# A change to a kernel

A Trainium2 kernel in raw Bass. Each change is traced through the code before it is run; then its result is given, and at the end why.

## The inputs

From the reference program:

~~~python
kernel_name = 'mk_prb_d4_jaxref_r8_b8c64a'
~~~

The reference program's inputs, by name, type and shape:

~~~text
L0_attn_x: float32 [16, 256, 128]
L0_attn_norm_weight: float32 [128]
L0_attn_Wk: float32 [64, 128]
L0_attn_Wv: float32 [128, 128]
L0_attn_Wq: float32 [64, 128]
L0_attn_eta: float32 [64]
L0_attn_Wout: float32 [128, 128]
L0_ffn_W1: float32 [512, 128]
L0_ffn_b1: float32 [512]
L0_ffn_W2: float32 [128, 512]
L0_ffn_b2: float32 [128]
L1_attn_norm_g: float32 [128]
L1_attn_norm_b: float32 [128]
L1_attn_qw: float32 [128, 128]
L1_attn_kw: float32 [128, 128]
L1_attn_vw: float32 [128, 128]
L1_attn_ow: float32 [128, 128]
L1_attn_ob: float32 [128]
L1_attn_ffn_norm_g: float32 [128]
L1_attn_ffn_norm_b: float32 [128]
L1_attn_w1: float32 [256, 128]
L1_attn_b1: float32 [256]
L1_attn_w2: float32 [128, 256]
L1_attn_b2: float32 [128]
L1_ffn_gate_w: float32 [128, 4]
L1_ffn_gate_b: float32 [4]
L1_ffn_dp_w1: float32 [128, 64]
L1_ffn_dp_b1: float32 [64]
L1_ffn_dp_w2: float32 [64, 1]
L1_ffn_dp_b2: float32 [1]
L1_ffn_ew1: float32 [4, 128, 256]
L1_ffn_eb1: float32 [4, 256]
L1_ffn_ew2: float32 [4, 256, 128]
L1_ffn_eb2: float32 [4, 128]
L2_attn_mem_W: float32 [128, 128]
L2_attn_mem_b: float32 [128]
L2_attn_P: float32 [10, 128]
L2_attn_Wi: float32 [128, 128]
L2_attn_bi: float32 [128]
L2_attn_Wl1: float32 [128, 128]
L2_attn_bl1: float32 [128]
L2_attn_Wl2: float32 [128, 128]
L2_attn_bl2: float32 [128]
L2_attn_Wo: float32 [128, 128]
L2_attn_bo: float32 [128]
L2_attn_fgate: float32 [1]
L2_attn_lrate: float32 [1]
L2_attn_Wg: float32 [128, 256]
L2_attn_bg: float32 [128]
L2_attn_W1: float32 [512, 128]
L2_attn_b1: float32 [512]
L2_attn_W2: float32 [128, 512]
L2_attn_b2: float32 [128]
L2_attn_g1: float32 [128]
L2_attn_be1: float32 [128]
L2_attn_g2: float32 [128]
L2_attn_be2: float32 [128]
L2_attn_g3: float32 [128]
L2_attn_be3: float32 [128]
L2_ffn_gate: float32 [128, 8]
L2_ffn_W1: float32 [8, 128, 512]
L2_ffn_b1: float32 [8, 512]
L2_ffn_W2: float32 [8, 512, 128]
L2_ffn_b2: float32 [8, 128]
L2_ffn_Ws1: float32 [128, 512]
L2_ffn_bs1: float32 [512]
L2_ffn_Ws2: float32 [512, 128]
L2_ffn_bs2: float32 [128]
L3_attn_w_qkv: float32 [384, 128]
L3_attn_b_qkv: float32 [384]
L3_attn_w_out: float32 [128, 128]
L3_attn_b_out: float32 [128]
L3_ffn_w1: float32 [8, 128, 512]
L3_ffn_b1: float32 [8, 512]
L3_ffn_w2: float32 [8, 512, 128]
L3_ffn_b2: float32 [8, 128]
L3_ffn_gate_w: float32 [128, 8]
L3_ffn_gate_b: float32 [8]
~~~

## The kernel

This version passes the check below. Parts that the changes do not touch are left out, as marked.

~~~python
import itertools
from collections import namedtuple
from contextlib import ExitStack
import numpy as np
import concourse.bass as bass
from concourse import mybir
ALU = mybir.AluOpType
ACT = mybir.ActivationFunctionType
F32 = mybir.dt.float32
I32 = mybir.dt.int32
BF16 = mybir.dt.bfloat16
AX = mybir.AxisListType.X
T = 4096
NB, S = 16, 256
TW = 512
NT = T // TW
# ... lines 17 to 23 left out
WEIGHTS = [
    ("wi", 128), ("wl1", 128), ("wl2", 128), ("memT", 128), ("wo2", 128), ("wg", 256),
    ("w21", 512), ("w22", 512), ("ws1", 512), ("ws2", 512), ("pT", 10),
    ("qkv", 384), ("w3o", 128), ("b2r", 128),
]
BIASES = [
# ... lines 30 to 35 left out
    ("bqkv", 3), ("bo3", 1), ("m3b1", 32), ("gb3", 8), ("bv3", 128),
]
CONSTS = [
    ("gin", 8), ("ident", 128), ("gout", 8), ("one", 128), ("mean", 128), ("blk", 128), ("hid", 16),
# ... lines 40 to 54 left out
def constants():
# ... lines 56 to 60 left out
    c["blk"] = (p[:, None] // C == p[None, :] // C)
# ... lines 62 to 100 left out
        self.sem, self.base = sem, base
# ... lines 102 to 104 left out
def program(nc, xT, early, wts, bia, con, m1, m2, m3, outT):
    with ExitStack() as ctx:
# ... lines 107 to 126 left out
        BIG = [sb(f"big{i}", [128, T]) for i in range(4)] + [KE[:, 0, :], KE[:, 1, :]]
# ... lines 128 to 132 left out
        TMP = sb("tmp", [128, 9, TW])
        G3T = sb("g3", [128, 768])
        SM = sb("sm", [128, 680])
        PS = ctx.enter_context(nc.psum_tensor("ps", [128, 8, 512], F32))
        def W(n, a=0, b=None):
            if n in EAT:
                o, w = EAT[n]
                return MW[:, 2048 + o + a:2048 + o + (w if b is None else b)]
            o, w = WAT[n]
            return WT[:, o + a:o + (w if b is None else b)]
        def B(n, a=0, b=None):
            o, w = BAT[n]
            return BI[:, o + a:o + (w if b is None else b)]
        def K(n, a=0, b=None):
            if n in EAT:
                return W(n, a, b)
            o, w = CAT[n]
            return CO[:, o + a:o + (w if b is None else b)]
# ... lines 151 to 159 left out
        def mm(e, out, lhsT, rhs, start=True, stop=True):
            return e.matmul(out, lhsT, rhs, start=start, stop=stop)
# ... lines 162 to 164 left out
        def act(e, out, in_, f, scale=1.0, bias=None, **kw):
            if f == ACT.Copy:
                return e.activation(out, in_, f, scale=scale, **kw)
            return e.activation(out, in_, f, bias=0.0 if bias is None else bias,
                                scale=scale, **kw)
# ... lines 170 to 183 left out
        def sl(t):
            return slice(t * TW, (t + 1) * TW)
# ... lines 186 to 212 left out
        VT, X, XN, XR, KB, EK, Q, U8 = BIG
# ... lines 214 to 249 left out
        def ln_act(e, q):
            act(e, rooted[:, q.i:q.i + 1], K(q.eps), ACT.Sqrt)
            for s in range(NT + 3):
# ... lines 253 to 258 left out
                if 0 < s <= NT:
                    t = s - 1
                    e.wait_ge(ln_cols, NT * q.i + t + 1)
                    act(e, rst(t), PS[:, 2 + t % 2, 0:4], ACT.Sqrt, bias=K(q.eps)).then_inc(ln_sqrt, 1)
                if s > 2 and q.be is not None:
                    t = s - 3
                    e.wait_ge(ln_norm, NT * q.i + t + 1)
                    act(e, q.dst[:, sl(t)], q.dst[:, sl(t)], ACT.Identity, bias=B(q.be)).then_inc(ln_beta, 1)
# ... lines 267 to 317 left out
        def first_norm_act(e):
            e.wait_ge(n0_eps, 1)
            for s in range(NT + 1):
# ... lines 321 to 325 left out
                if s > 0:
                    t = s - 1
                    e.wait_ge(ln_cols, t + 1)
                    act(e, rst2(t)[:, 0:4], PS[:, 2 + t % 2, 0:4], ACT.Sqrt, bias=K("eps5")).then_inc(n0_sqrt, 1)
                    act(e, rst2(t)[:, 4:8], PS[:, 2 + t % 2, 0:4], ACT.Sqrt, scale=1.0 + 1e-6, bias=eps11).then_inc(n0_sqrt, 1)
                if s in (4, 5):
                    e.wait_ge(s_e, 16)
                    act(e, TMP[:, 3 + s, :], W("f1" if s == 4 else "f2"), ACT.Abs, accum_out=qs[:, s - 4:s - 3]).then_inc(tq_sum, 1)
# ... lines 334 to 357 left out
        def quant_round_dve(e, dn, n, j):
            ts(e, W(n), W(n), qs[:, 4 + j:5 + j], 1.0, MU, MN).then_inc(dv, 1); e.wait_ge(dv, dn.up())
            ts(e, W(n), W(n), -1.0, RND, MX, AD).then_inc(dv, 1); e.wait_ge(dv, dn.up())
            ts(e, W(n), W(n), -RND, None, AD).then_inc(dv, 1); dn.up()
# ... lines 362 to 382 left out
        def ffn_act(e, h0, t0, nh, func, b1, a=0, b=NT):
            for g in range(a * nh, b * nh):
                e.wait_ge(ff_h, h0 + g + 1)
                act(e, TMP[:, g % 4, :], PS[:, g % 3, :], func, bias=b1(g % nh)).then_inc(ff_act, 1)
        def ffn_dve(e, t0, x0, bias, dst, a, b=None, tiles=range(NT)):
            for t in tiles:
                e.wait_ge(ff_o, t0 + t + 1)
                stt(e, dst[:, sl(t)], PS[:, 4 + t % 2, :], bias, a[:, sl(t)], AD, AD).then_inc(ff_fin, 1)
# ... lines 391 to 398 left out
        def kqv_pe(e):
            for t in range(NT):
                if t > 1:
                    e.wait_ge(*kq_kphi(t - 1))
                mm(e, PS[:, t % 2, :], W("wk"), XR[:, sl(t)]).then_inc(kq_k.sem, 1)
                if t > 1:
                    e.wait_ge(*kq_qphi(t - 1))
                mm(e, PS[:, 2 + t % 2, :], W("wq"), XR[:, sl(t)]).then_inc(kq_q.sem, 1)
                if t > 1:
                    e.wait_ge(*kq_vc(t - 1))
                mm(e, PS[:, 4 + t % 2, :], W("wv"), XR[:, sl(t)]).then_inc(kq_v.sem, 1)
# ... lines 410 to 469 left out
        def chunk_pe(e, c):
# ... lines 471 to 477 left out
            mm(e, PS[:, 6, 0:128], cv(XR, c), W("wv"))
# ... lines 479 to 482 left out
        def spread_pe(e, g):
# ... lines 484 to 486 left out
            mm(e, PS[:, 7, 0:128], K("blk"), E2.rearrange("p k c s -> p (k c s)")).then_inc(tb_rep.sem, 1)
        def squares_pe(e, g):
            e.wait_ge(*tb_e5(g + 1))
            mm(e, PS[:, 7, :], K("blk"), E5.rearrange("p c t s -> p (c t s)")).then_inc(tb_vv.sem, 1)
        def first_pe(e):
            for g in range(NC + 2):
                for c in chunks(g)[:1]:
                    chunk_pe(e, c)
                if g < NC:
# ... lines 496 to 498 left out
                    mm(e, PS[:, g % 3, :], W("f1", 128 * j, 128 * j + 128), BIG[2][:, sl(t)]).then_inc(f0_h.sem, 1)
                if g > 1:
# ... lines 501 to 504 left out
                    p = mm(e, PS[:, 3 + t % 2, :], W("f2", 128 * j, 128 * j + 128), HID[:, (g - 2) % 4, :], start=(j == 0), stop=(j == 3))
# ... lines 506 to 513 left out
        def first_act(e):
            for g in range(NC):
                e.wait_ge(*f0_h(g + 1))
                act(e, HID[:, g % 4, :], PS[:, g % 3, :], ACT.Relu, bias=B("f1b", g % 4, g % 4 + 1)).then_inc(f0_act.sem, 1)
                for c in chunks(g):
                    e.wait_ge(*tb_tok(c + 1))
                    act(e, VTOK[:, c, :], PS[:, 6, 0:128], ACT.Identity, accum_out=VS[:, c:c + 1]).then_inc(tb_tokc.sem, 1)
                    act(e, EKT[:, c, :], PS[:, 6, 128:192], ACT.Identity, accum_out=EKS[:, c:c + 1]).then_inc(tb_tokc.sem, 1)
# ... lines 522 to 690 left out
        def scan_pe(e):
            cross_pe(e, 1)
            for c in range(NC):
                if c:
# ... lines 695 to 714 left out
                    mm(e, PS[:, 7, 0:96], K("blk"), exA, start=True, stop=False)
                    e.wait_ge(*sc_ex(c))
                    mm(e, PS[:, 7, 0:96].rearrange("p (j x) -> p j x", x=12)[:, :, 0:9], K("blk"), ex, start=False, stop=True).then_inc(sc_exp.sem, 1)
# ... lines 718 to 733 left out
        def scan_act(e):
            for c in range(NC):
                if c:
# ... lines 737 to 744 left out
                    for a in range(5):
                        scaled_act(e, a)
                        if a == 2:
                            e.wait_ge(*sc_dd(c))
                            act(e, exA[:, 0:92:13], one8r, ACT.Identity, scale=x10[:, 9:10]).then_inc(sc_dg.sem, 1)
                    scaled_weights_act(e, c)
                for t in range(C):
                    e.wait_ge(*sc_z(8 * c + t + 1))
                    a = act(e, Wst[:, t:t + 1], zv, ACT.Sqrt, scale=-1.0, bias=D[:, t, 9:10] if t else None)
# ... lines 754 to 762 left out
                    act(e, Pv, Wst[:, t:t + 1], ACT.Sqrt, scale=D[:, t, t:t + 1], bias=A_[:, 0, 0:1]).then_inc(sc_r.sem, 1)
# ... lines 764 to 771 left out
        def scaled_weights_act(e, c):
# ... lines 773 to 775 left out
            act(e, wcr, wc, ACT.Identity, scale=rR).then_inc(sc_vwr.sem, 1)
            e.wait_ge(*sc_vw(c))
            act(e, vwr, vw, ACT.Identity, scale=rR).then_inc(sc_vwr.sem, 1)
        def scaled_act(e, a):
            act(e, Mst[:, a, :], Mst[:, a, :], ACT.Identity, scale=Rc[:, a:a + 1]).then_inc(sc_scl.sem, 1)
# ... lines 781 to 891 left out
        def cross_dve(e, c, hf):
            if hf == 0:
                e.wait_ge(*sc_cross(c))
            tt(e, XMK[c % 2][:, 256 * hf:256 * hf + 256].rearrange("p (k n) -> p k n", k=2), PS[:, 0, 256 * hf:256 * hf + 256].rearrange("p (k n) -> p k n", k=2),
               K("blk").rearrange("p (k n) -> p k n", k=1).broadcast_to((128, 2, 128)), MU).then_inc(sc_xm.sem, 1)
# ... lines 897 to 955 left out
        def mo_pe(e):
            for s in range(NA + 2):
# ... lines 958 to 970 left out
                if 0 < s <= NA:
# ... lines 972 to 975 left out
                    mm(e, PS[:, 2 + a % 2, 0:128], TMP[:, a % 2, 0:128], W("wout")).then_inc(mo_fold.sem, 1)
# ... lines 977 to 1004 left out
        def gnorm_dev_act(e, i):
            e.wait_ge(gn_var, i + 1)
            act(e, gsc[:, 0:16], gsc[:, 0:16], ACT.Sqrt, bias=K("eps5")).then_inc(gn_sd, 1)
        def gnorm_rows_act(e, i, src, dst, rows):
            e.wait_ge(gn_ab, i + 1)
            for n in rows:
                act(e, dst[:, n * S:(n + 1) * S], src[:, n * S:(n + 1) * S], ACT.Identity,
                    scale=gsc[:, n:n + 1], bias=gsc[:, 16 + n:17 + n])
# ... lines 1013 to 1045 left out
        def qk_pe(e):
            for s in range(NU + 2):
                if s < NU:
# ... lines 1049 to 1051 left out
                    mm(e, PS[:, s % 3, :], W("k1" if s % 2 else "q1"), XG[:, sl(s // 2)]).then_inc(qk_ps.sem, 1)
# ... lines 1053 to 1112 left out
        def ret_vk_pe(e, n):
# ... lines 1114 to 1116 left out
            mm(e, PS[:, 4, 0:128], XG[:, c0:c0 + 128], W("v1"))
            mm(e, PS[:, 4, 128:256], XG[:, c0 + 128:c0 + 256], W("v1"))
# ... lines 1119 to 1123 left out
        def ret_out_pe(e, n):
# ... lines 1125 to 1127 left out
            mm(e, PS[:, 7, 0:256], W("o1"), YT[n % 2]).then_inc(re_o.sem, 1)
# ... lines 1129 to 1173 left out
        def ret_km_act(e, n):
# ... lines 1175 to 1177 left out
            for r in range(4):
                act(e, KM[i][:, r, :], KF[:, c0:c0 + S], ACT.Identity, scale=K("rm", r, r + 1)).then_inc(re_km.sem, 1)
# ... lines 1180 to 1209 left out
        def ret_sbd_dve(e, n):
# ... lines 1211 to 1213 left out
            tt(e, SBD[n % 2], PS[:, 4, 384:512], K("blk"), MU).then_inc(re_sbd.sem, 1)
# ... lines 1215 to 1245 left out
        def logits_dve(e, dn, i, n, bias, dst, bank=0):
            e.wait_ge(lg_ps, i)
            if bias is None:
                cp(e, dst[:, 0:32 * n], PS[:, bank, 0:32 * n]).then_inc(dv, 1); e.wait_ge(dv, dn.up())
            else:
                tt(e, r3(dst, n), r3(PS[:, bank, :], n),
                   bias.rearrange("p (b e) -> p b e", b=1).broadcast_to((128, 32, n)), AD).then_inc(dv, 1)
# ... lines 1253 to 1269 left out
        def gate1_hidden_pe(e, s):
            if s > 1:
                e.wait_ge(g1_act, s - 1)
            mm(e, PS[0:64, 1 + s % 2, :], W("dw1"), XN1[:, sl(s)]).then_inc(g1_h, 1)
        def gate1_ent_pe(e, t):
            e.wait_ge(g1_act, t + 1)
            for j in range(4):
                p = mm(e, PS[:, 7, 4 * t + j:4 * t + j + 1], TMP[0:64, t % 3, 128 * j:128 * j + 128], W("dw2")[0:64, :])
            p.then_inc(g1_ent, 1)
        def gate1_logits_pe(e, blocks):
            for k in blocks:
                p = mm(e, PS[:, 3, 4 * k:4 * k + 4], XN1[:, 128 * k:128 * k + 128], W("gw1"))
# ... lines 1282 to 1304 left out
        def gate1_hidden_act(e, t):
# ... lines 1306 to 1308 left out
            act(e, TMP[0:64, t % 3, :], PS[0:64, 1 + t % 2, :], ACT.Relu, bias=B("db1")[0:64, :]).then_inc(g1_act, 1)
# ... lines 1310 to 1317 left out
        def norm2_act(e):
# ... lines 1319 to 1323 left out
            act(e, ab, ab, ACT.Ln, bias=K("one")[:, 0:1]).then_inc(g1_ln, 1)
# ... lines 1325 to 1409 left out
        def de_act_(e):
            for u in range(DU):
# ... lines 1412 to 1416 left out
                for j in range(2):
                    g = 2 * u + j
                    e.wait_ge(*de_h(g + 1))
                    act(e, TMP[:, g % 4, :], PS[:, g % 3, :], ACT.Relu, bias=B("eb1", 2 * x + j, 2 * x + j + 1)).then_inc(de_act.sem, 1)
# ... lines 1421 to 1441 left out
        XN, XT, X1, H1, H2, KN, DG = BIG[1], BIG[2], BIG[3], BIG[4], BIG[5], BIG[6], BIG[7]
# ... lines 1443 to 1447 left out
        def xturn_pe(e, i, norm, banks, w):
            for f in range(FILLS):
# ... lines 1450 to 1455 left out
                for k in range(k0, k1):
                    p = mm(e, PS[:, banks[f % 3], 136 * (k - k0):136 * (k - k0) + 136], XN[:, 128 * k:128 * k + 128], w)
# ... lines 1458 to 1629 left out
        def tails_pe(e):
            e.wait_ge(xt_cv, 5)
            e.wait_ge(xt_ca, 6)
            for q_ in range(4):
                for j in range(4):
                    n0 = 256 * (4 * q_ + j) + 96
                    p = tr(e, PS[0:32, 3 + q_, 128 * j:128 * j + 128], XN[:, n0:n0 + 32])
# ... lines 1637 to 1641 left out
        def win_pe(e):
            for s in range(32 + 3):
                if s < 32:
# ... lines 1645 to 1647 left out
                    mm(e, PS[:, s % 3, 0:nk], XN[:, q0:q0 + 128], XN[:, q0 + 128 - nk:q0 + 128]).then_inc(wn_s.sem, 1)
# ... lines 1649 to 1669 left out
        def win_act(e):
            for s in range(32 + 2):
                if s < 32:
                    sc_ = TMP[:, s % 6, 0:wk(s)]
                    e.wait_ge(*wn_neg(s + 1))
                    act(e, sc_, sc_, ACT.Exp, bias=wm[:, s:s + 1], accum_out=wz[:, s:s + 1]).then_inc(wn_exp.sem, 1)
# ... lines 1676 to 1681 left out
        def win_dve(e, dn):
            e.wait_ge(*tk_tc(1))
            e.wait_ge(*tk_bc(1))
            for s in range(32 + 3):
# ... lines 1686 to 1706 left out
                if s > 2:
# ... lines 1708 to 1710 left out
                    tt(e, X1[:, q0:q0 + 128], PS[:, 3 + k % 3, 256:384], XN[:, q0:q0 + 128], AD).then_inc(wn_x.sem, 1)
# ... lines 1712 to 1718 left out
        def kun(u):
            return (XN[:, sl(u)], KN[:, sl(u)], TW) if u < NT else (W("pT"), pkn, 10)
# ... lines 1721 to 1780 left out
        def mem_pe(e):
            for s in range(NT + 4):
                if s <= NT:
# ... lines 1784 to 1786 left out
                    mm(e, PS[:, s % 2, 0:n], W("wi"), kn_).then_inc(me_kp.sem, 1)
                if 0 < s <= NT + 1:
# ... lines 1789 to 1793 left out
                    mm(e, PS[:, 2 + u % 2, 0:n], W("wl1"), TMP[:, u % 6, 0:n]).then_inc(me_h1.sem, 1)
                if 1 < s <= NT + 2:
# ... lines 1796 to 1800 left out
                    mm(e, PS[:, 4 + u % 2, 0:n], W("wl2"), TMP[:, 6 + u % 3, 0:n]).then_inc(me_h2.sem, 1)
                if s > 2:
# ... lines 1803 to 1807 left out
                    mm(e, PS[:, 6 + u % 2, 0:n], W("memT"), h2).then_inc(me_pr.sem, 1)
        def mem_act(e):
            for s in range(NT + 3):
                if s <= NT:
# ... lines 1812 to 1815 left out
                    act(e, TMP[:, s % 6, 0:n], PS[:, s % 2, 0:n], ACT.Identity, bias=B("bi")).then_inc(me_kpc.sem, 1)
                if 0 < s <= NT + 1:
# ... lines 1818 to 1822 left out
                    act(e, TMP[:, 6 + u % 3, 0:n], PS[:, 2 + u % 2, 0:n], ACT.Silu, bias=B("bl1")).then_inc(me_h1c.sem, 1)
                if s > 1:
# ... lines 1825 to 1827 left out
                    act(e, h2, PS[:, 4 + u % 2, 0:n], ACT.Silu, bias=B("bl2")).then_inc(me_h2c.sem, 1)
# ... lines 1829 to 1866 left out
        def grad_dve(e, dn):
# ... lines 1868 to 1871 left out
            stt(e, wnew, W("memT"), gsx[:, 1:2], wnew, MU, AD).then_inc(gr_new.sem, 1)
# ... lines 1873 to 1877 left out
        def gate_pe(e):
            e.wait_ge(*gr_new(1))
            for s in range(NT + 2):
# ... lines 1881 to 1884 left out
                if 0 < s <= NT:
# ... lines 1886 to 1889 left out
                    mm(e, PS[:, 2 + t % 2, :], W("wo2"), TMP[:, t % 3, :]).then_inc(mg_o.sem, 1)
                if s > 1:
# ... lines 1892 to 1895 left out
                    mm(e, PS[:, 4 + t % 2, :], W("wg", 0, 128), X1[:, sl(t)], stop=False)
                    mm(e, PS[:, 4 + t % 2, :], W("wg", 128, 256), MO[:, sl(t)], start=False).then_inc(mg_g.sem, 1)
        def gate_act(e):
            for s in range(NT + 2):
                if s < NT:
# ... lines 1901 to 1903 left out
                    act(e, TMP[:, s % 3, :], PS[:, s % 2, :], ACT.Identity, bias=B("memb")).then_inc(mg_mc.sem, 1)
                if 0 < s <= NT:
                    t = s - 1
                    e.wait_ge(*mg_o(t + 1))
                    act(e, MO[:, sl(t)], PS[:, 2 + t % 2, :], ACT.Identity, bias=B("bo2")).then_inc(mg_oc.sem, 1)
                if s > 1:
# ... lines 1910 to 1913 left out
                    act(e, TMP[:, 3 + t % 3, :], PS[:, 4 + t % 2, :], ACT.Sigmoid, bias=B("bg")).then_inc(mg_gc.sem, 1)
# ... lines 1915 to 1972 left out
                        e.wait_ge(*ex_act(g - 2))
                    mm(e, PS[:, g % 3, :], MW[:, 512 * x + 128 * j:512 * x + 128 * j + 128], TMP[:, 4 + x % 2, :]).then_inc(ex_h.sem, 1)
                    if j == 1 and x + 1 < 8:
                        ex_turn_pe(e, x + 1)
                    if j == 3 and x:
                        ex_back_pe(e, x - 1)
                if g > 1:
                    x, j = (g - 2) // 4, (g - 2) % 4
                    e.wait_ge(*ex_act(g - 1))
                    if j == 0 and x > 1:
                        e.wait_ge(*ex_y(x - 1))
                    p = mm(e, PS[:, 4 + x % 2, :], MW[:, 4096 + 512 * x + 128 * j:4096 + 512 * x + 128 * j + 128],
                           TMP[:, (g - 2) % 4, :], start=(j == 0), stop=(j == 3))
                    if j == 3:
                        p.then_inc(ex_o.sem, 1)
            ex_back_pe(e, 7)
        def routed_pe(e):
            e.wait_ge(s_a, 16)
            for k in range(8):
                if k > 1:
                    e.wait_ge(*ex_add(k - 1))
                quad(e, PS[:, 6 + k % 2, :], lambda q: BIG[6][:, 512 * k + 128 * q:512 * k + 128 * q + 128]).then_inc(ex_at.sem, 1)
        def ex_copy_act(e, x):
            e.wait_ge(*ex_t(x + 1))
            act(e, TMP[:, 4 + x % 2, :], PS[:, 3, :], ACT.Copy).then_inc(ex_xc.sem, 1)
        def ex_out_act(e, x):
            e.wait_ge(*ex_o(x + 1))
            if x > 1:
                e.wait_ge(*ex_b(x - 1))
            act(e, TMP[:, 6 + x % 2, :], PS[:, 4 + x % 2, :], ACT.Identity, bias=B("m2b2", x, x + 1)).then_inc(ex_y.sem, 1)
        def experts_act(e):
            ex_copy_act(e, 0)
            for g in range(32):
                x, j = g // 4, g % 4
                e.wait_ge(*ex_h(g + 1))
                act(e, TMP[:, g % 4, :], PS[:, g % 3, :], ACT.Gelu_apprx_tanh,
                    bias=B("m2b1", g, g + 1)).then_inc(ex_act.sem, 1)
                if j == 1:
                    if x:
                        ex_out_act(e, x - 1)
                    if x + 1 < 8:
                        ex_copy_act(e, x + 1)
            ex_out_act(e, 7)
        def experts_dve(e):
            for x in range(8):
                e.wait_ge(*ex_b(x + 1))
                for q in range(4):
                    ts(e, YO[x][:, 128 * q:128 * q + 128], PS[:, 6 + x % 2, 128 * q:128 * q + 128],
                       gx(x)[:, 136 * q + 128 + x:136 * q + 129 + x], None, MU).then_inc(ex_ts.sem, 1)
        def routed_dve(e):
            for k in range(8):
                e.wait_ge(*ex_at(k + 1))
                tt(e, X1_[:, sl(k)], X1_[:, sl(k)], PS[:, 6 + k % 2, :], AD).then_inc(ex_add.sem, 1)
        def experts_pool(e):
            e.wait_ge(s_z, 16)
            for x in range(8):
                if x:
                    e.wait_ge(s_s[x - 1], 64)
                e.wait_ge(*ex_ts(4 * x + 4))
                for q in range(4):
                    c = 4 * x + q
                    e.indirect_dma_start(d_acc, bass.IndirectOffsetOnAxis(ap=IX[:, c:c + 1], axis=0),
                                         YO[x][:, 128 * q:128 * q + 128], None, compute_op=AD).then_inc(s_s[x], 16)
        def experts_sp(e):
            e.wait_ge(s_s[7], 64)
            e.dma_start(BIG[6][:, :].rearrange("p (b d) -> p b d", b=32),
                        d_acc.rearrange("(b p) d -> p b d", p=128)).then_inc(s_a, 16)
        t1_ix, t1_cnt = signals("vector", 1, 1)
        t1_tot, = signals("tensor", 1)
        XU = BIG[5]
        XU3 = XU[:, :].rearrange("p (b d) -> p b d", b=32)
        m32 = small(32)
        SCR = BIG[7][:, 3072:4096]
        nt, e1, e2 = SCR[:, 0:8], SCR[:, 8:16], SCR[:, 16:24]
        expf, oh, ohT = SCR[:, 32:72], SCR[:, 80:400].rearrange("p (i e) -> p i e", e=8), SCR[:, 400:440]
        b1t = SCR[:, 440:600].rearrange("p (i j) -> p i j", j=4)
        EXI, IXP = SCR[:, 600:640].bitcast(I32), IX
        def top1_pe(e):
            xturn_pe(e, 1, LN3, (4, 5, 6), GOUT)
            e.wait_ge(*t1_cnt(1))
            mm(e, PS[:, 1, 0:8], K("one"), cnt8).then_inc(t1_tot.sem, 1)
            prefix_pe(e, 1, R[0])
        def top1_act(e):
            xturn_act(e, 1, (4, 5, 6), XU, R[0], 0, 128)
            softmax_act(e, 2, 8)
        def top1_dve(e, dn):
            xturn_dve(e, 1, (4, 5, 6), XU, R[0], 0, 128)
            tt(e, r3(R[0], 8), r3(R[0], 8), b32(B("gb3")), AD).then_inc(dv, 1); e.wait_ge(dv, dn.up())
            softmax_dve(e, dn, 2, 8)
            m, p3 = m32, r3(R[0], 8)
            red(e, m, p3, MX).then_inc(dv, 1); e.wait_ge(dv, dn.up())
            tt(e, p3, p3, bc(m, 8), ALU.is_equal).then_inc(dv, 1); e.wait_ge(dv, dn.up())
            tt(e, p3, p3, K("desc").rearrange("p (b e) -> p b e", b=1).broadcast_to((128, 32, 8)), MU).then_inc(dv, 1)
            e.wait_ge(dv, dn.up())
            red(e, m, p3, MX).then_inc(dv, 1); e.wait_ge(dv, dn.up())
            tt(e, p3, p3, bc(m, 8), ALU.is_equal).then_inc(tk_in, 1); e.wait_ge(tk_in, 1)
            red(e, cnt8, R[0].rearrange("p (b e) -> p e b", e=8)).then_inc(t1_cnt.sem, 1)
            e.wait_ge(*t1_tot(1))
            ts(e, e1, PS[:, 1, 0:8], 127.0, None, AD).then_inc(dv, 1); e.wait_ge(dv, dn.up())
            cp(e, nt.bitcast(I32), e1).then_inc(dv, 1); e.wait_ge(dv, dn.up())
            ts(e, e1.bitcast(I32), nt.bitcast(I32), 7, None, ALU.arith_shift_right).then_inc(dv, 1); e.wait_ge(dv, dn.up())
            cp(e, nt, e1.bitcast(I32)).then_inc(dv, 1); e.wait_ge(dv, dn.up())
            cp(e, e1, nt).then_inc(dv, 1); e.wait_ge(dv, dn.up())
            x, y = e1, e2
            for sh in (1, 2, 4):
                cp(e, y[:, 0:sh], x[:, 0:sh]).then_inc(dv, 1); e.wait_ge(dv, dn.up())
                tt(e, y[:, sh:8], x[:, sh:8], x[:, 0:8 - sh], AD).then_inc(dv, 1); e.wait_ge(dv, dn.up())
                x, y = y, x
            pre, tot = R[1], R[2]
            prefix_dve(e, dn, 1, pre, tot)
            tt(e, y, x, nt, SU).then_inc(dv, 1); e.wait_ge(dv, dn.up())
            ts(e, y, y, 128.0, None, MU).then_inc(dv, 1); e.wait_ge(dv, dn.up())
            tt(e, r3(pre, 8), r3(pre, 8), b32(y), AD).then_inc(dv, 1); e.wait_ge(dv, dn.up())
            tt(e, pre, pre, R[0], MU).then_inc(dv, 1); e.wait_ge(dv, dn.up())
            red(e, m, r3(pre, 8)).then_inc(dv, 1); e.wait_ge(dv, dn.up())
            cp(e, IXP, m).then_inc(t1_ix.sem, 1)
            tt(e, oh, *outer(K("i40"), 40, x, 8), ALU.is_ge).then_inc(dv, 1); e.wait_ge(dv, dn.up())
            red(e, expf, oh).then_inc(dv, 1); e.wait_ge(dv, dn.up())
            ts(e, expf, expf, 7.0, None, MN).then_inc(dv, 1); e.wait_ge(dv, dn.up())
            cp(e, EXI, expf).then_inc(dv, 1); e.wait_ge(dv, dn.up())
            tt(e, oh, *outer(expf, 40, K("i40", 0, 8), 8), ALU.is_equal).then_inc(dv, 1); e.wait_ge(dv, dn.up())
            ts(e, ohT, expf, K("pcol"), None, ALU.is_equal).then_inc(dv, 1); e.wait_ge(dv, dn.up())
            pr4 = TMP[:, 0:3, :].rearrange("p a n -> p (a n)")[:, 0:1280].rearrange("p (i j e) -> p i j e", j=4, e=8)
            tt(e, pr4, oh.rearrange("p i (j e) -> p i j e", j=1).broadcast_to((128, 40, 4, 8)),
               B("m3b1").rearrange("p (i e j) -> p i j e", i=1, e=8).broadcast_to((128, 40, 4, 8)), MU).then_inc(dv, 1)
            e.wait_ge(dv, dn.up())
            red(e, b1t, pr4).then_inc(dv, 1); e.wait_ge(dv, dn.up())
        def top1_pool(e):
            e.wait_ge(*t1_ix(1))
            e.wait_ge(xt_ca, 12)
            e.wait_ge(xt_cv, 10)
            e.wait_ge(s_zx, 16)
            for k in range(32):
                e.indirect_dma_start(d_xs, bass.IndirectOffsetOnAxis(ap=IXP[:, k:k + 1], axis=0),
                                     XU3[:, k, :], None).then_inc(s_sx, 16)
        QF3, KF3, VF = BIG[2], BIG[3], BIG[4]
        VF3 = VF[:, :].rearrange("p (b d) -> p b d", b=32)
# ... lines 2110 to 2140 stand in the diff
                   B("bv3").rearrange("p (b d) -> p b d", b=1).broadcast_to((128, 4, 128)), AD).then_inc(l3_vc.sem, 1)
        EN = BIG[6]
        esum, et = small(8), small(2)
        en_sq, en_rt = signals("scalar", 8, 8)
# ... lines 2145 to 2150 stand in the diff
            e.wait_ge(*l3_qc(NT))
            for s in range(NT + 1):
                if s < NT:
                    if s > 2:
                        e.wait_ge(*en_ps(s - 2))
                    act(e, TMP[:, 3 + s % 3, :], QF3[:, sl(s)], ACT.Square).then_inc(en_sq.sem, 1)
                if s:
                    t = s - 1
                    e.wait_ge(*en_ps(t + 1))
                    act(e, EN[:, sl(t)], PS[:, 2 + t % 2, :], ACT.Sqrt, accum_out=esum[:, t:t + 1]).then_inc(en_rt.sem, 1)
        def energy_dve(e):
            e.wait_ge(*en_rt(NT))
            red(e, et[:, 0:1], esum).then_inc(en_sum.sem, 1)
# ... lines 2164 to 2169 stand in the diff
            return buf[:, 2048 * i:2048 * i + 2048].bitcast(BF16).rearrange("p (h n) -> p h n", h=16)
        bufs = [(half(BIG[5], 0), half(BIG[5], 1)), (half(BIG[1], 0), half(BIG[1], 1)), (half(MW, 2), half(MW, 3))]
        def rows(n):
            return 64 * (n % 4 in (1, 2))
        def qk_set(n):
            return bufs[(2 * (n // 4) + n % 4 // 2) % 3]
        PTT = [BIG[6][:, 512 * i:512 * i + 512].rearrange("p (a n) -> p a n", a=2) for i in range(8)]
        AT = BIG[7]
        PTT += [AT[:, 3072 + 512 * i:3584 + 512 * i].rearrange("p (a n) -> p a n", a=2) for i in range(2)]
        PQ = [[AT[:, 768 * i + 384 * j:768 * i + 384 * j + 384].bitcast(BF16).rearrange("p (a n) -> p a n", a=3)
               for j in range(2)] for i in range(2)]
        V32 = [TMP[:, 5 + 2 * i:7 + 2 * i, :].rearrange("p a (h d) -> p a h d", d=32) for i in range(2)]
        RES = AT[:, 1536:1792]
        M3 = [AT[:, 2368 + 128 * i:2496 + 128 * i].bitcast(BF16) for i in range(2)]
        MXB = [AT[:, 2080 + 48 * i:2128 + 48 * i].bitcast(BF16).rearrange("p (a k h) -> p a k h", a=2, h=16) for i in range(2)]
        MX_ = [AT[:, 1856 + 32 * i:1888 + 32 * i].rearrange("p (a h) -> p a h", a=2) for i in range(2)]
        MXR = AT[:, 2048:2080].rearrange("p (a h) -> p a h", a=2)
        IDB = AT[:, 1792:1856].bitcast(BF16)
        ZR = AT[:, 1920:1952]
        CX, CT = TMP[:, 2, 0:256], TMP[:, 2, 256:512]
        def head(h):
            return 4 * (h % 4) + h // 4
        YG = MW[:, 0:4096].rearrange("p (b d) -> p b d", b=32)
        XSA, XSB = BIG[6], BIG[7][:, 2048:3072]
        ONES = float(np.array([0x3F803F80], np.uint32).view(np.float32)[0])
        xs3 = d_xs.rearrange("(i p) d -> p i d", p=128)
        ys3 = d_ys.rearrange("(i p) d -> p i d", p=128)
        NI = 40
        retire()
        e3_t, e3_h, e3_y = signals("tensor", 40, 40, 40)
        e3_x, e3_ra = signals("scalar", 40, 120)
        e3_rv, e3_o, e3_one, e3_zero, e3_w = signals("vector", 40, 40, 2, 2, 40)
        def tile(i):
            return XSA[:, 128 * i:128 * i + 128] if i < 32 else XSB[:, 128 * (i - 32):128 * (i - 31)]
        def group(g):
            return (XSA[:, 1024 * g:1024 * g + 1024] if g < 4 else XSB).rearrange("p (i d) -> p i d", i=8)
        def e3_sp(e):
            e.wait_ge(s_sx, 512)
            e.wait_ge(stage_end, 3 * 16)
            for g in range(5):
                e.dma_start(group(g), xs3[:, 8 * g:8 * g + 8, :]).then_inc(s_lx[g], 16)
        def e3_store_sp(e):
            for g in range(5):
                e.wait_ge(*e3_o(8 * g + 8))
                e.dma_start(ys3[:, 8 * g:8 * g + 8, :], group(g)).then_inc(s_wy, 16)
        def e3_pe(e):
            e.wait_ge(s_m3, 16)
            for s in range(NI + 2):
                if s < NI:
                    e.wait_ge(s_lx[s // 8], 16)
                    if s > 1:
                        e.wait_ge(*e3_x(s - 1))
                    tr(e, PS[:, s % 2, 0:128], tile(s)).then_inc(e3_t.sem, 1)
                if 0 < s <= NI:
                    i = s - 1
                    if i > 1:
                        e.wait_ge(*e3_ra(3 * (i - 1)))
                        e.wait_ge(*e3_rv(i - 1))
                    e.wait_ge(*e3_x(i + 1))
                    e.wait_ge(*e3_w(i + 1))
                    for j in range(4):
                        p = mm(e, PS[:, 2 + i % 2, 128 * j:128 * j + 128], TMP[:, 1 + 3 * (i % 2), 128 * j:128 * j + 128], TMP[:, 0, 128 * (i % 2):128 * (i % 2) + 128])
                    p.then_inc(e3_h.sem, 1)
                if s > 1:
                    i = s - 2
                    o = PS[:, 4 + i % 2, 0:128]
                    if i > 1:
                        e.wait_ge(*e3_o(i - 1))
                    x = e.value_load(EXI[0:1, i:i + 1], min_val=0, max_val=7)
                    e.matmul(o, ohT[:, i:i + 1].broadcast_to((128, 128)), W("b2r"), start=True, stop=False)
                    e.wait_ge(*e3_ra(3 * i + 3))
                    e.wait_ge(*e3_rv(i + 1))
                    for j in range(4):
                        p = e.matmul(o, TMP[:, 2 + i % 2, 128 * j:128 * j + 128], MW[:, bass.ds(x * 512 + (4096 + 128 * j), 128)],
                                     start=False, stop=(j == 3))
                    p.then_inc(e3_y.sem, 1)
        def e3_act(e):
            for s in range(NI + 1):
# ... lines 2248 to 2252 left out
                if s > 0:
# ... lines 2254 to 2257 left out
                    for j in range(3):
                        act(e, TMP[:, 2 + i % 2, 128 * j:128 * j + 128], PS[:, 2 + i % 2, 128 * j:128 * j + 128], ACT.Relu,
                            bias=b1t[:, i, j:j + 1]).then_inc(e3_ra.sem, 1)
# ... lines 2261 to 2295 left out
        def build_pool(e, gn, n):
            i = n % 2
            for j, src in ((0, QF3), (1, KF3)):
# ... lines 2299 to 2415 left out
        def out_pe(e, n):
# ... lines 2417 to 2421 left out
            mm(e, PS[:, 5, 0:256], W("w3o"), CT, start=True, stop=False)
# ... lines 2423 to 2522 left out
        block = ctx.enter_context(nc.Block())
        def f1_(j):
            return W("f1", 128 * j, 128 * j + 128)
        def f2_(j):
            return W("f2", 128 * j, 128 * j + 128)
        @block.sync
        def _(e):
            loads(e)
            tables_sp(e)
            scan_sp(e)
            e.wait_ge(stage_end, 3 * 4)
            e.dma_start(WT[:, :], wts).then_inc(s_w, 16)
            e.wait_ge(*de_o(DU))
            e.dma_start(MW[:, :], m2).then_inc(s_m2, 16)
            e.wait_ge(stage_end, 3 * 10)
            topk_sp(e)
            fetch_sp(e)
            experts_sp(e)
            e.wait_ge(ff_o, 3 * NT)
            e.dma_start(MW[:, :], m3).then_inc(s_m3, 16)
            e3_sp(e)
            for n in range(4):
                parts_sp(e, n)
                set_sp(e, n)
            parts_sp(e, 4)
            e3_store_sp(e)
            e.wait_ge(stage_end, 3 * 17)
            attend_sp(e)
        @block.tensor
        def _(e):
            st = Count()
            loaded(e)
            first_norm_pe(e)
            barrier(e, st.up())
            e.wait_ge(s_e, 16)
            kqv_pe(e)
            barrier(e, st.up())
            first_pe(e)
            barrier(e, st.up())
            scan_pe(e)
            barrier(e, st.up())
            mo_pe(e)
            ln_pe(e, LN1, lambda t: mo_add(2 * t + 2))
            norm1_pe(e)
            barrier(e, st.up())
            qk_pe(e)
            barrier(e, st.up())
            ret_pe(e)
            barrier(e, st.up())
            norm2_pe(e)
            barrier(e, st.up())
            ffn_pe(e, 0, 0, 2, XG, lambda j: W("w11", 128 * j, 128 * j + 128), lambda j: W("w12", 128 * j, 128 * j + 128))
            barrier(e, st.up())
            de_pe(e)
            ln_pe(e, LN2, lambda t: de_add(3 * NT + t + 1))
            topk_pe(e)
            barrier(e, st.up())
            win_pe(e)
            barrier(e, st.up())
            listed(e)
            pairs_pe(e)
            ln_pe(e, LNA)
            barrier(e, st.up())
            kn_pe(e)
            barrier(e, st.up())
            mem_pe(e)
            barrier(e, st.up())
            grad_pe(e)
            barrier(e, st.up())
            gate_pe(e)
            ln_pe(e, LNB, lambda t: mg_x(t + 1))
            ffn_pe(e, 16, 8, 4, DG, lambda j: W("w21", 128 * j, 128 * j + 128), lambda j: W("w22", 128 * j, 128 * j + 128), LNB)
            ln_pe(e, LNC, lambda t: (ff_fin, NT + t + 1))
            experts_pe(e)
            ffn_pe(e, 48, 16, 4, XN, lambda j: W("ws1", 128 * j, 128 * j + 128), lambda j: W("ws2", 128 * j, 128 * j + 128))
# ... lines 2598 to 2605 stand in the diff
            attend_pe(e)
        @block.scalar
        def _(e):
            st = Count()
            loaded(e)
            first_norm_act(e)
            barrier(e, st.up())
            kqv_act(e)
            barrier(e, st.up())
            first_act(e)
            barrier(e, st.up())
            scan_act(e)
            barrier(e, st.up())
            mo_act(e)
            ln_act(e, LN1)
            norm1_act(e)
            barrier(e, st.up())
            qk_act(e)
            barrier(e, st.up())
            ret_act(e)
            barrier(e, st.up())
            norm2_act(e)
            barrier(e, st.up())
            ffn_act(e, 0, 0, 2, ACT.Silu, lambda j: B("b11", j, j + 1), 0, 6)
            weights1_act(e)
            ffn_act(e, 0, 0, 2, ACT.Silu, lambda j: B("b11", j, j + 1), 6, 8)
            barrier(e, st.up())
            de_act_(e)
            ln_act(e, LN2)
            topk_act(e)
            barrier(e, st.up())
            win_act(e)
            barrier(e, st.up())
            listed(e)
            pairs_act(e)
            ln_act(e, LNA)
            barrier(e, st.up())
            kn_act(e)
            barrier(e, st.up())
            mem_act(e)
            barrier(e, st.up())
            grad_act(e)
            barrier(e, st.up())
            gate_act(e)
            ln_act(e, LNB)
            ffn_act(e, 16, 8, 4, ACT.Silu, lambda j: B("b21", j, j + 1))
            ln_act(e, LNC)
            experts_act(e)
# ... lines 2654 to 2661 stand in the diff
            attend_act(e)
        @block.vector
        def _(e):
            st, dn = Count(), Count()
            loaded(e)
            first_norm_dve(e, dn)
            barrier(e, st.up())
            kqv_dve(e, dn)
            barrier(e, st.up())
            first_dve(e, dn)
            barrier(e, st.up())
            scan_dve(e, dn)
            barrier(e, st.up())
            mo_dve(e)
            e.wait_ge(*mo_add(NB))
            ln_dve(e, LN1)
            norm1_dve(e, dn)
            barrier(e, st.up())
            qk_dve(e)
            barrier(e, st.up())
            ret_dve(e)
            barrier(e, st.up())
            norm2_dve(e, dn)
            barrier(e, st.up())
            count1_dve(e, dn)
            ffn_dve(e, 0, 0, B("b12"), X1_, X1_, XA, range(0, 6))
            weights1_dve(e, dn)
            ffn_dve(e, 0, 0, B("b12"), X1_, X1_, XA, range(6, 8))
            barrier(e, st.up())
            de_dve(e)
            ln_dve(e, LN2)
            topk_dve(e, dn)
            barrier(e, st.up())
            win_dve(e, dn)
            barrier(e, st.up())
            listed(e)
            ln_dve(e, LNA)
            barrier(e, st.up())
            kn_dve(e, dn)
            barrier(e, st.up())
            list_dve(e)
            e.wait_ge(*tk_ix(8))
            mem_dve(e)
            barrier(e, st.up())
            grad_dve(e, dn)
            barrier(e, st.up())
            gate_dve(e)
            e.wait_ge(*mg_x(NT))
            fetch_dve(e)
            ln_dve(e, LNB)
            ffn_dve(e, 8, 8, B("b22"), H1, DG)
            ln_dve(e, LNC)
            experts_dve(e)
            ffn_dve(e, 16, 16, B("bs2"), X1_, X1_, H1)
# ... lines 2716 to 2722 stand in the diff
            barrier(e, st.up())
            attend_dve(e, dn)
        @block.gpsimd
        def _(e):
            gn = Count()
            loaded(e)
            e.wait_ge(stage_end, 3 * 3)
            scan_pool(e)
            e.wait_ge(stage_end, 3 * 6)
            ret_pool(e)
            e.wait_ge(stage_end, 3 * 11)
            places_pool(e, gn)
            e.wait_ge(ln_norm, NT * LNB.i + NT)
            fetch_pool(e)
            experts_pool(e)
            top1_pool(e)
            e.wait_ge(stage_end, 3 * 16)
            attend_pool(e, gn)
def kernel(**inp):
    import concourse.bacc as bacc
    from concourse.bass_utils import run_bass_kernel_spmd as run
    f = {k: np.asarray(v) for k, v in inp.items()}
    def pad(a):
        out = np.zeros((128, a.shape[1]), np.float32)
        out[:a.shape[0]] = a
        return out
    def blocks(a):
        n = a.shape[0] // 128
        return a.reshape(n, 128, a.shape[1]).transpose(1, 0, 2).reshape(128, -1)
    def col(a):
        return a.reshape(-1, 128).T
    def row(a):
        return np.broadcast_to(a.reshape(1, -1), (128, a.size))
    L0, L1, L2, L3 = "L0_attn_", "L1_attn_", "L2_attn_", "L3_attn_"
    w = dict(
        wk=np.concatenate([f[L0 + "Wk"].T] * 2, 1), wq=np.concatenate([f[L0 + "Wq"].T] * 2, 1), wv=f[L0 + "Wv"].T,
        wout=f[L0 + "Wout"].T, f1=f["L0_ffn_W1"].T, f2=blocks(f["L0_ffn_W2"].T),
        q1=f[L1 + "qw"].T, k1=f[L1 + "kw"].T, v1=f[L1 + "vw"].T, o1=f[L1 + "ow"].T, w11=f[L1 + "w1"].T,
        w12=blocks(f[L1 + "w2"].T), gw1=f["L1_ffn_gate_w"], dw1=f["L1_ffn_dp_w1"], dw2=pad(f["L1_ffn_dp_w2"]),
        wi=f[L2 + "Wi"].T, wl1=f[L2 + "Wl1"].T, wl2=f[L2 + "Wl2"].T, memT=f[L2 + "mem_W"].T, wo2=f[L2 + "Wo"].T,
        wg=blocks(f[L2 + "Wg"].T), w21=f[L2 + "W1"].T, w22=blocks(f[L2 + "W2"].T), gw2=f["L2_ffn_gate"],
        ws1=f["L2_ffn_Ws1"], ws2=blocks(f["L2_ffn_Ws2"]), pT=f[L2 + "P"].T,
        qkv=f[L3 + "w_qkv"].T, w3o=f[L3 + "w_out"].T, gw3=f["L3_ffn_gate_w"],
        b2r=pad(f["L3_ffn_b2"]))
    b = dict(
        nw=col(f[L0 + "norm_weight"]), eta=np.concatenate([f[L0 + "eta"]] * 2).reshape(128, 1),
        f1b=col(f["L0_ffn_b1"]), f2b=col(f["L0_ffn_b2"]),
        g1=col(f[L1 + "norm_g"]), b1n=col(f[L1 + "norm_b"]), ob1=col(f[L1 + "ob"]), fg1=col(f[L1 + "ffn_norm_g"]),
        fb1=col(f[L1 + "ffn_norm_b"]), b11=col(f[L1 + "b1"]), b12=col(f[L1 + "b2"]),
        gb1=row(f["L1_ffn_gate_b"]), db1=pad(f["L1_ffn_dp_b1"].reshape(-1, 1)), db2=row(f["L1_ffn_dp_b2"]),
        eb1=col(f["L1_ffn_eb1"].reshape(-1)), eb2=col(f["L1_ffn_eb2"].reshape(-1)),
        memb=col(f[L2 + "mem_b"]), bi=col(f[L2 + "bi"]), bl1=col(f[L2 + "bl1"]), bl2=col(f[L2 + "bl2"]),
        bo2=col(f[L2 + "bo"]), fgate=row(f[L2 + "fgate"]), lrate=row(f[L2 + "lrate"]), bg=col(f[L2 + "bg"]),
        b21=col(f[L2 + "b1"]), b22=col(f[L2 + "b2"]), g21=col(f[L2 + "g1"]), be21=col(f[L2 + "be1"]),
        g22=col(f[L2 + "g2"]), be22=col(f[L2 + "be2"]), g23=col(f[L2 + "g3"]), be23=col(f[L2 + "be3"]),
        m2b1=col(f["L2_ffn_b1"].reshape(-1)), m2b2=col(f["L2_ffn_b2"].reshape(-1)), bs1=col(f["L2_ffn_bs1"]),
        bs2=col(f["L2_ffn_bs2"]),
        bqkv=col(f[L3 + "b_qkv"]), bo3=col(f[L3 + "b_out"]), m3b1=col(f["L3_ffn_b1"].reshape(-1)),
        gb3=row(f["L3_ffn_gate_b"]), bv3=row(f[L3 + "b_qkv"][256:384]))
    def moe(w1, w2):
        e = w1.shape[0]
        return np.concatenate([w1.transpose(1, 0, 2).reshape(128, -1),
                               w2.reshape(e, -1, 128, 128).transpose(2, 0, 1, 3).reshape(128, -1)], 1)
    c = dict(constants(), gin=w["gw2"], gout=w["gw3"])
    arrays = {
        "xT": f["L0_attn_x"].reshape(NB, NC, C, 128).transpose(3, 1, 0, 2).reshape(128, T),
        "early": np.concatenate([w[n] for n, _ in EARLY] + [c[n] for n, _ in ECONSTS], 1),
        "wts": np.concatenate([w[n] for n, _ in WEIGHTS], 1),
        "bia": np.concatenate([b[n] for n, _ in BIASES], 1),
        "con": np.concatenate([c[n] for n, _ in CONSTS], 1),
        "m1": moe(f["L1_ffn_ew1"], f["L1_ffn_ew2"]),
        "m2": moe(f["L2_ffn_W1"], f["L2_ffn_W2"]),
        "m3": moe(f["L3_ffn_w1"], f["L3_ffn_w2"]),
    }
    arrays = {k: np.ascontiguousarray(v, dtype=np.float32) for k, v in arrays.items()}
# ... lines 2798 to 2803 left out
~~~

## The check

Each version is built for the chip and then run in the instruction-level simulator with its race detector on. The run must end, and the outputs must be finite and agree with the reference within bounds. A version can fail by a data race, a semaphore race, a deadlock, NaN or inf, wrong values, a read of memory that it has not written, or a refusal by the build. The simulator fills memory that was never written with NaN and refuses most reads of bytes that still belong to an earlier tile.

## Change 1, to the kernel above

~~~diff
--- before.py
+++ after.py
@@ -2110,31 +2110,33 @@
         l3_q, l3_k, l3_v = signals("tensor", 8, 8, 8)
         l3_qc, l3_kc = signals("scalar", 8, 8)
         l3_vc, = signals("vector", 8)
-        def qkv_pe(e):
+        QB = (2, 3, 7)
+        def queries3_pe(e, a, b):
+            for t in range(a, b):
+                if t > 2:
+                    e.wait_ge(*l3_qc(t - 2))
+                mm(e, PS[:, QB[t % 3], :], W("qkv", 0, 128), XN[:, sl(t)]).then_inc(l3_q.sem, 1)
+        def keys3_pe(e):
             for t in range(NT):
-                if t > 1:
-                    e.wait_ge(*l3_qc(t - 1))
-                mm(e, PS[:, 2 + t % 2, :], W("qkv", 0, 128), XN[:, sl(t)]).then_inc(l3_q.sem, 1)
                 if t > 1:
                     e.wait_ge(*l3_kc(t - 1))
                 mm(e, PS[:, 4 + t % 2, :], W("qkv", 128, 256), XN[:, sl(t)]).then_inc(l3_k.sem, 1)
+        def values3_pe(e):
             for t in range(NT):
-                e.wait_ge(*en_sq(t + 1))
-                if t > 1:
-                    e.wait_ge(*en_rt(t - 1))
-                mm(e, PS[:, 2 + t % 2, :], K("blk"), TMP[:, 3 + t % 3, :]).then_inc(en_ps.sem, 1)
                 if t > 1:
                     e.wait_ge(*l3_vc(t - 1))
                 for j in range(4):
                     p = mm(e, PS[:, 6 + t % 2, 128 * j:128 * j + 128], XN[:, 512 * t + 128 * j:512 * t + 128 * j + 128], W("qkv", 256, 384))
                 p.then_inc(l3_v.sem, 1)
-        def qkv_act(e):
+        def queries3_act(e):
             for t in range(NT):
                 e.wait_ge(*l3_q(t + 1))
-                act(e, QF3[:, sl(t)], PS[:, 2 + t % 2, :], ACT.Identity, bias=B("bqkv", 0, 1)).then_inc(l3_qc.sem, 1)
+                act(e, QF3[:, sl(t)], PS[:, QB[t % 3], :], ACT.Identity, bias=B("bqkv", 0, 1)).then_inc(l3_qc.sem, 1)
+        def keys3_act(e):
+            for t in range(NT):
                 e.wait_ge(*l3_k(t + 1))
                 act(e, KF3[:, sl(t)], PS[:, 4 + t % 2, :], ACT.Identity, bias=B("bqkv", 1, 2)).then_inc(l3_kc.sem, 1)
-        def qkv_dve(e):
+        def values3_dve(e):
             for t in range(NT):
                 e.wait_ge(*l3_v(t + 1))
                 tt(e, VF3[:, 4 * t:4 * t + 4, :], PS[:, 6 + t % 2, :].rearrange("p (b d) -> p b d", b=4),
@@ -2145,6 +2147,12 @@
         en_ps, en_tot = signals("tensor", 8, 1)
         en_sum, en_thr = signals("vector", 1, 1)
         def energy_pe(e):
+            for t in range(NT):
+                e.wait_ge(*en_sq(t + 1))
+                if t > 1:
+                    e.wait_ge(*en_rt(t - 1))
+                mm(e, PS[:, 2 + t % 2, :], K("blk"), TMP[:, 3 + t % 3, :]).then_inc(en_ps.sem, 1)
+        def energy_sum_pe(e):
             e.wait_ge(*en_sum(1))
             mm(e, PS[:, 1, 0:1], K("one"), et[:, 0:1]).then_inc(en_tot.sem, 1)
         def energy_act(e):
@@ -2164,6 +2172,7 @@
             e.wait_ge(*en_tot(1))
             ts(e, et[:, 1:2], PS[:, 1, 0:1], 0.1 / (128.0 * T), None, MU).then_inc(en_thr.sem, 1)
             e.wait_ge(*en_thr(1))
+            e.wait_ge(*l3_kc(NT))
             stt(e, KF3[:, :], EN[:, :], et[:, 1:2], KF3[:, :], ALU.is_gt, MU)
         ISQ = float(np.float32(1.0) / np.sqrt(np.float32(8.0)))
         def half(buf, i):
@@ -2598,8 +2607,11 @@
             routed_pe(e)
             ln_pe(e, LN3, lambda t: ex_add(t + 1))
             top1_pe(e)
-            qkv_pe(e)
+            queries3_pe(e, 5, NT)
             energy_pe(e)
+            keys3_pe(e)
+            values3_pe(e)
+            energy_sum_pe(e)
             barrier(e, st.up())
             e3_pe(e)
             barrier(e, st.up())
@@ -2654,8 +2666,9 @@
             ffn_act(e, 48, 16, 4, ACT.Gelu_apprx_tanh, lambda j: B("bs1", j, j + 1))
             ln_act(e, LN3)
             top1_act(e)
-            qkv_act(e)
+            queries3_act(e)
             energy_act(e)
+            keys3_act(e)
             barrier(e, st.up())
             e3_act(e)
             barrier(e, st.up())
@@ -2716,7 +2729,7 @@
             routed_dve(e)
             ln_dve(e, LN3)
             top1_dve(e, dn)
-            qkv_dve(e)
+            values3_dve(e)
             energy_dve(e)
             barrier(e, st.up())
             e3_dve(e)
~~~

### Trace

1. The hunks in order.
 - Definitions: `qkv_pe` is split into `queries3_pe(e, a, b)`, `keys3_pe` and `values3_pe`. Queries take banks `QB = (2, 3, 7)`, with the wait `l3_qc(t - 2)` from t = 3 on. Keys stay on banks 4 and 5, values on 6 and 7.
 - `qkv_act` becomes `queries3_act` (reads `QB[t % 3]`, writes `QF3`) and `keys3_act` (writes `KF3`). `qkv_dve` is renamed `values3_dve`.
 - The `blk` matmuls on banks 2 and 3 move into `energy_pe`; the old one-matmul `energy_pe` becomes `energy_sum_pe` (bank 1).
 - `energy_dve` gains `e.wait_ge(*l3_kc(NT))` before the `stt` on `KF3`.
 - Tensor block: `queries3_pe(e, 5, NT)`, `energy_pe`, `keys3_pe`, `values3_pe`, `energy_sum_pe`.
 - Scalar block: `queries3_act`, `energy_act`, `keys3_act`.
 - Vector block: `values3_dve`, then `energy_dve`.

2. Query tiles, tensor side. NT = T // TW = 4096 // 512 = 8. The call is `queries3_pe(e, 5, NT)`, so `for t in range(a, b)` runs t = 5, 6, 7. That is three matmuls and three increments of `l3_q.sem`, where the old loop made eight. The question is who issues tiles 0 to 4.

3. The name `queries3_pe` first appears in this diff, and its only call among the changed lines is the one with 5. The unchanged code could not already run a call to it, because before the change the name did not exist and that code passed. `top1_pe`, the block just ahead, is printed whole and unchanged: `xturn_pe`, a wait on `t1_cnt(1)`, one matmul into bank 1, and `prefix_pe`. None of those can issue a new query tile. The `l3_q` signal is only created by `l3_q, l3_k, l3_v = signals("tensor", 8, 8, 8)`, and `queries3_pe` holds its only increment in the changed code. The removed `qkv_pe` held the other. So nobody issues tiles 0 to 4.

4. First trip on the tensor engine: t = 5. Since 5 > 2, the engine meets `e.wait_ge(*l3_qc(t - 2))`, which is `l3_qc(3)`, before its first query matmul. Three increments of `l3_qc.sem` are needed, and they come from `act(e, QF3[:, sl(t)], ...).then_inc(l3_qc.sem, 1)` for t = 0, 1, 2 in `queries3_act`.

5. First trip on the scalar engine: t = 0. `queries3_act` meets `e.wait_ge(*l3_q(t + 1))`, which is `l3_q(1)`. One increment of `l3_q.sem` is needed, and its only source is the tensor matmul that sits behind the wait for `l3_qc(3)`. The tensor engine waits for the scalar engine's third copy, and the scalar engine waits for the tensor engine's first matmul. Both counts are at their start, so neither wait can be met.

6. Could a leftover semaphore value meet either wait? `signals` is in a left-out part; the handles carry `self.sem, self.base = sem, base`, and waits are written as calls such as `l3_q(1)`. With a base the target lies above earlier users' counts, and the earlier stages keep the increments the passing version made. The printed lines give no source for an extra count. The wait stays unmet.

7. Could it be only a slow start, with the loop recovering? Even if the wait at t = 5 were somehow passed, `l3_q` would reach 3 in all, while `queries3_act` with t = 3 waits for `l3_q(4)`. The scalar engine would stop there, and `energy_act` with its `e.wait_ge(*l3_qc(NT))` would never be reached. The stop therefore holds by two separate counts.

8. The other engines at that moment. The vector engine goes through `top1_dve` and then waits in `values3_dve` for `l3_v(1)`, which `values3_pe` would give later in the tensor stream. GpSimd can finish the scatters of `top1_pool` and then waits for `stage_end` at 3 * 16. SP waits for the same count in `e3_sp`. None of these increments `l3_q` or `l3_qc`, so none can break the cycle.

9. Does any changed access run before the stop and race first? The tensor engine's first changed instruction is the wait itself, the scalar engine's first is the wait on `l3_q(1)`, and the vector engine's first is the wait on `l3_v(1)`. No new PSUM or SBUF access has been issued, so a bank conflict or stale read cannot come earlier from this change.

10. The remaining places, briefly, as if all eight query tiles were issued.
 - Query bank reuse: t = 3 reuses bank 2 and waits for `l3_qc(1)`, the copy of tile 0; t = 7 reuses bank 3 and waits for `l3_qc(5)`, the copy of tile 4. The three-bank distance is right.
 - `energy_pe` writes bank 2 after `en_sq(1)`, which follows `e.wait_ge(*l3_qc(NT))` in `energy_act`. All query banks have been read by then, bank 7 included, so `values3_pe` on bank 7 is ordered too.
 - Energy bank reuse: t = 2 waits for `en_rt(1)`, the `Sqrt` that read bank 2. The `TMP` slots 3 + s % 3 are guarded by `en_ps(s - 2)`.
 - `keys3_pe` t = 2 waits for `l3_kc(1)`. The scalar engine reaches `keys3_act` after `energy_act`, and the tensor engine has issued all the energy matmuls by then, so no second cycle arises.
 - `KF3` in the `stt` is now read after `e.wait_ge(*l3_kc(NT))`, which closes the read that the later keys would otherwise leave open.
 - `energy_sum_pe` follows `values3_pe`, whose waits on `l3_vc` are served before the vector engine enters `energy_dve`. No cycle there.

11. Weighing. The reordered stage is consistent apart from the tile range. The call starting at 5 leaves five query tiles without a producer, and its first wait, `l3_qc(3)`, faces `l3_q(1)` on the scalar engine. The Trainium skill's page on debugging hangs names an unsatisfiable set of semaphore waits as a usual cause of a hang, and this is one on every schedule. The forecast is that the run stops after `top1_pe` with the tensor and scalar engines waiting on each other, before any output is complete.

Verdict before the run: it deadlocks (chance of passing: 2 in 100).

### Result

The version deadlocked.

~~~text
DeadlockException: Deadlock detected!
simulate(): machine quiescent with 59 timeline(s) still parked — deadlock:
  core 0 I-16491: parked on SemWait { wait: SyncWait { sync_type: semaphore, id: 137, ant_name: Some("tensor_1"), wait_mode: sem_ge_imm, wait_value: Some(88), wait_reg: None }, receive_overhead_ns: 8 }
  core 0 I-185: parked on SemWait { wait: SyncWait { sync_type: semaphore, id: 100, ant_name: Some("stage_end"), wait_mode: sem_ge_imm, wait_value: Some(48), wait_reg: None }, receive_overhead_ns: 0 }
  core 0 I-25347: parked on SemWait { wait: SyncWait { sync_type: semaphore, id: 232, ant_name: Some("tensor_40"), wait_mode: sem_ge_imm, wait_value: Some(10), wait_reg: None }, receive_overhead_ns: 7 }
[cut]
~~~

## Trying a fix

Steps 3 to 5 found this: `queries3_pe(e, 5, NT)` leaves tiles 0 to 4 unissued. The parked wait for `stage_end` at 48 is step 8's 3 * 16; `tensor_1` at 88 and `tensor_40` at 10 are likely consumer waits, since their bases are not printed. The range must start at 0.

~~~diff
--- before.py
+++ after.py
@@ -2608,5 +2608,5 @@
             ln_pe(e, LN3, lambda t: ex_add(t + 1))
             top1_pe(e)
-            queries3_pe(e, 5, NT)
+            queries3_pe(e, 0, NT)
             energy_pe(e)
             keys3_pe(e)
~~~

Tiles 0 to 2 now issue without a wait, and tiles 3 to 7 wait for copies 1 to 5, so `l3_q` and `l3_qc` both reach 8 and `energy_act` can start. The new risk is bank 7, now written by tile 2 before the energy pass; its last printed reader is ordered by `ex_add`, but `prefix_pe` is not printed. The three-bank reuse and the later key wait look sound, so a pass is expected. Chance of passing: 90 in 100.

The patched version passed the check.

The run confirms that with all eight query tiles issued the stage ends and passes; the patched version was not run on a chip. It cures the fault and adds no extra order. It gives up what a range starting at 5 leaves room for: tiles 0 to 4 issued earlier, ahead of the prefix work in `top1_pe`. A call there, after `xturn_pe`, would be another place. The run does not prove each hunk alone.

## Why change 1 failed

The rule comes from the code: a wait can be met only by increments that do not themselves depend on that wait. The skill page on hangs lists unsatisfiable semaphore waits as a cause. Before the change, `qkv_pe` ran all eight tiles and issued tiles 0 and 1 with no wait on `l3_qc`, so `qkv_act` always had a first tile to copy. A chip would hang too, since the waits are real semaphore waits (not run).

The trace in hindsight. The forecast was right and so was the cause. Steps 2 to 5 decided it, and they hold. The 3 in step 7 is an upper bound: past t = 5, the tile t = 6 waits for `l3_qc(4)` too.

Step 6 rested on the left-out `signals` for the claim that no leftover count helps. The result agrees but does not settle it, since by step 7's count the scalar engine would still stop short of `l3_q(8)` with any leftover of fewer than five counts on `l3_q`, even if t = 5 were let through. Step 10 judged the rest of the change sound with all eight tiles issued, and the patched version, which issues them in one call, agrees so far as the simulator checks.

To carry over. When one loop is split into a function taking a range, add up the ranges of all its calls against the consumer's loop, and check that the first wait of each call can be met by tiles already issued.
